# A change to a kernel

A Trainium2 kernel in raw Bass. Each change is traced through the code before it is run; then its result is given, and at the end why.

## The inputs

The reference program's inputs, by name, type and shape:

~~~text
L0_attn_hidden_states: float32 [1, 1024, 256]
L0_attn_q_proj_w: float32 [3072, 256]
L0_attn_kv_a_proj_w: float32 [128, 256]
L0_attn_kv_a_ln_w: float32 [64]
L0_attn_kv_b_proj_w: float32 [4096, 64]
L0_attn_o_proj_w: float32 [256, 2048]
L0_ffn_router_weight: float32 [64, 256]
L0_ffn_gate_up_proj: float32 [64, 256, 192]
L0_ffn_down_proj: float32 [64, 96, 256]
L1_attn_w_f: float32 [256, 256]
L1_attn_w_i: float32 [256, 256]
L1_attn_w_v: float32 [256, 256]
L1_attn_w_q: float32 [256, 256]
L1_attn_w_ro: float32 [256, 256]
L1_attn_w_aux: float32 [256, 256]
L1_attn_w_up: float32 [256, 256]
L1_attn_w_gate: float32 [256, 256]
L1_attn_w_down: float32 [256, 256]
L1_attn_init_state: float32 [256]
L1_ffn_router_w: float32 [256, 8]
L1_ffn_w1: float32 [8, 256, 1024]
L1_ffn_w2: float32 [8, 512, 256]
L1_ffn_w_gate: float32 [256, 1024]
L1_ffn_w_up: float32 [256, 1024]
L1_ffn_w_down: float32 [1024, 256]
~~~

## The kernel

This version passes the check below. Parts that the changes do not touch are left out, as marked.

~~~python
import concourse.bass as bass
from concourse import mybir
from contextlib import ExitStack
P = 128
T, HID = 1024, 256
TILES = T // P
HC = HID // P
HEADS, NOPE, ROPE, VDIM, RANK = 16, 128, 64, 128, 64
QDIM = NOPE + ROPE
PAIRS = HEADS // 2
LN_EPS, RMS_EPS = 1e-5, 1e-6
BANK = 512
MASKED = -1e30
E0, TOP0, CAP, I0 = 64, 8, 128, 96
SLOTS = E0 * CAP
E1, TOP1, I1, SH = 8, 2, 512, 1024
QUAD = 4
# ... lines 18 to 23 stand in the diff
          w_mix, router1, w1, w2, sh_gate, sh_up, sh_down, out):
    f32, f32r, bf16, i32, u32 = (mybir.dt.float32, mybir.dt.float32r, mybir.dt.bfloat16,
                                 mybir.dt.int32, mybir.dt.uint32)
    ALU, ACT, AX = mybir.AluOpType, mybir.ActivationFunctionType, mybir.AxisListType
    ctx = ExitStack()
    with ctx:
        def sb(name, shape, dt=f32):
            return ctx.enter_context(nc.sbuf_tensor(name, shape, dt))
        def sem(name):
            return ctx.enter_context(nc.semaphore(name))
        def carve(area):
            at = [0]
            def cut(*dims):
# ... lines 37 to 39 left out
                piece = area[:, at[0]:at[0] + n]
                at[0] += n
                if len(dims) == 2:
                    piece = piece.rearrange("p (a b) -> p a b", a=dims[0])
                elif len(dims) == 3:
# ... lines 45 to 47 left out
        area1 = sb("area1", [P, HEADS * T])
# ... lines 49 to 53 left out
        ident = sb("ident", [P, P])
        ident_bf = sb("ident_bf", [P, P], bf16)
        causal = sb("causal", [P, P], bf16)
        minus_half = sb("minus_half", [P, TILES])
        x_in = cutA2(TILES, HID)
        prob_rows = [area2[:, 2048 + 1024 * m:3072 + 1024 * m] for m in range(6)] + [
            area4[:, 1024 + 1024 * m:2048 + 1024 * m] for m in range(ROWS_KEPT - 6)]
# ... lines 61 to 63 left out
        xT_hi = sb("xT_hi", [P, HC, T], f32r)
        xT_lo = sb("xT_lo", [P, HC, T], f32r)
        wkv_a = cutA3(HC, P)
        lnw = sb("lnw", [P, RANK])
        wkb = cutA3(HEADS, RANK)
# ... lines 69 to 73 left out
        weff_lo = sb("weff_lo", [P, 2, HC, P], f32r)
        wvo = cutA3(HEADS * HID)
        qT = area1
        q_hi = sb("q_hi", [P, 2, P], f32r)
        q_lo = sb("q_lo", [P, 2, P], f32r)
        q_his = [q_hi[:]] + [weff_hi[:, u] for u in range(2)]
        q_los = [q_lo[:]] + [weff_lo[:, u] for u in range(2)]
        ms = sb("ms", [P, TILES])
        rms = sb("rms", [P, TILES])
# ... lines 83 to 91 stand in the diff
        sgd = sb("sgd", [P, 2, BANK])
        ctxT = sgd
        zeros_bf = sb("zeros_bf", [P, HID], bf16)
        stats = sb("stats", [P, 6])
        mv = sb("mv", [P, 2, 2])
        rstd = sb("rstd", [P, 2])
        x1 = sb("x1", [P, TILES, HID])
        zero_rows = area4[:, 6144 - T:]
        cutB4b = carve(area4[:, 1024:])
        router0 = sb("router0", [P, HC, E0])
        earlier = sb("earlier", [P, P], bf16)
        ones_bf = sb("ones_bf", [P, P], bf16)
        iota_e = sb("iota_e", [P, E0])
        spare = cutB4(TILES, TOP0)
        x1T = sb("x1T", [P, HC, P])
        logits = cutB4(E0)
        left = cutB4(E0)
# ... lines 109 to 111 left out
        chosen = sb("chosen", [P, TILES, E0], bf16)
        chosen_before = sb("chosen_before", [P, TILES, E0], bf16)
        place = cutB4(E0)
        onehot = wkb.rearrange("p h r -> p (h r)")[:, 0:TOP0 * E0].rearrange("p (a b) -> p a b", a=TOP0)
        placed = wkb.rearrange("p h r -> p (h r)")[:, TOP0 * E0:].rearrange("p (a b) -> p a b", a=TOP0)
# ... lines 117 to 148 left out
        x3T_hi, x3T_lo = xT_hi, xT_lo
        shw_hi, shw_lo = (k[:].rearrange("p (u m c n) -> p u m c n", u=2, m=2, c=HC) for k in (kT_hi, kT_lo))
        hs = cutD3(SC, BANK)
        cutE3 = carve(area3[:, TILES * HID + HC * T:])
        xd, xdT = cutE3(2, HID), cutE3(2, HC, P)
        hd, hdT = cutE3(BANK), cutE3(2, BANK)
# ... lines 155 to 177 left out
        result = area1[:, TILES * TOP1 * HID:TILES * (TOP1 + 1) * HID].rearrange("p (t n) -> p t n", t=TILES)
        xd_d = nc.dram_tensor("xd_d", (BLOCKS * P, HID), f32).ap()
        yd_d = nc.dram_tensor("yd_d", (BLOCKS * P, HID), f32).ap()
        xe_d = nc.dram_tensor("xe_d", (SLOTS + T * TOP0, HID), f32).ap()
        ye_d = nc.dram_tensor("ye_d", (SLOTS, HID), f32).ap()
        banks = [ctx.enter_context(nc.psum_tensor(f"scores{u}", [P, 2 * BANK], f32)) for u in range(2)]
        pT = [ctx.enter_context(nc.psum_tensor(f"probsT_ps{u}", [P, BANK], f32)) for u in range(2)]
        misc = ctx.enter_context(nc.psum_tensor("misc_ps", [P, BANK], f32))
# ... lines 186 to 194 stand in the diff
        consts, made = sem("consts"), sem("made")
        x_split, kv_ready, sq_done, keys_done, kT_ps, k_split, lat_split = (
            sem(n) for n in ("x_split", "kv_ready", "sq_done", "keys_done", "kT_ps", "k_split", "lat_split"))
        weff_ps, weff_f32, weff_split, wvo_ps, wvo_done, qT_ps, qT_done = (
            sem(n) for n in ("weff_ps", "weff_f32", "weff_split", "wvo_ps", "wvo_done", "qT_ps", "qT_done"))
        q_half, q_split, scores_ready, max_ready, probs_ready = (
            sem(n) for n in ("q_half", "q_split", "scores_ready", "max_ready", "probs_ready"))
        pT_ps, hi_done, lo_done, ctx_step, ctx_copied, rinv_done, out_ready, out_read = (
            sem(n) for n in ("pT_ps", "hi_done", "lo_done", "ctx_step", "ctx_copied", "rinv_done", "out_ready",
                             "out_read"))
# ... lines 205 to 207 left out
        block = ctx.enter_context(nc.Block())
        zeroed, ld_router0, x1T_psd, x1T_done, logits_done, logits_read, chosen_done, place_done, place_read, send_done = (
            sem(n) for n in ("zeroed", "ld_router0", "x1T_psd", "x1T_done", "logits_done", "logits_read", "chosen_done",
                             "place_done", "place_read", "send_done"))
# ... lines 212 to 238 left out
        rec_ps = [[half[0], half[1], half[2]], [half[3], pT[0], pT[1]]]
        passed = sem("passed")
        shw_half, shw_split, x3T_half, x3T_split = (sem(n) for n in ("shw_half", "shw_split", "x3T_half", "x3T_split"))
        x1_flat = x1[:].rearrange("p t n -> p (t n)")
# ... lines 243 to 274 left out
            return TILES + (t if isinstance(t, int) and t < 2 else 2 * t - 2)
        def rank3(t):
            return TILES + (2 * t + 3 if not isinstance(t, int) or t < TILES - 2 else TILES + t)
        def tile_of(G):
            return G // SETS
        def blocks_to(G):
            q, g = divmod(G, SETS)
            return SETS * q * (q + 1) // 2 + g * (q + 1)
# ... lines 283 to 292 stand in the diff
            for G in range(GROUPS + 2):
                for i in range(QUAD):
                    body(G, i, QUAD * G + i)
        @block.sync
        def _(sp):
            sp.dma_start(xT_in[:], xT.rearrange("(c p) t -> p c t", p=P)).then_inc(ld_xT, 16)
            sp.dma_start(wkv_a[:], wkv_aT.rearrange("(c p) n -> p c n", p=P)).then_inc(ld_kv, 16)
            sp.dma_start(wkb[:], wkv_b.rearrange("(h a p) r -> a p h r", a=2, p=P)[0]).then_inc(ld_head[0], 16)
            sp.dma_start(lnw[:], bass.AP(kv_ln.tensor, 0, [[0, P], [1, RANK]])).then_inc(ld_head[1], 16)
            wq_v = wq.rearrange("(h d) n -> d h n", d=QDIM)
            wr_v = wq_ropeT.rearrange("(c p) (h r) -> p c h r", p=P, h=HEADS)
# ... lines 304 to 322 left out
            sp.dma_start(router0[:], router0T.rearrange("(c p) e -> p c e", p=P)).then_inc(ld_router0, 16)
# ... lines 324 to 344 left out
            sp.wait_ge(pT_ps, blocks_to(GROUPS))
# ... lines 346 to 361 left out
            with sp.Fori(1, E0 // RING) as i:
# ... lines 363 to 365 left out
            sp.wait_ge(ye_ps, E0)
# ... lines 367 to 392 left out
        @block.gpsimd
        def _(pool):
            pool.memset(ident[:], 0.0).then_inc(made, 1)
            pool.memset(causal[:], 0.0).then_inc(made, 1)
# ... lines 397 to 399 left out
            pool.affine_select(out=ident[:], in_=ident[:], compare_op=ALU.not_equal, fill=1.0, base=0,
                               pattern=[[-1, P]], channel_multiplier=1).then_inc(made, 1)
            pool.affine_select(out=causal[:], in_=causal[:], compare_op=ALU.is_ge, fill=MASKED, base=0,
                               pattern=[[-1, P]], channel_multiplier=1).then_inc(made, 1)
            pool.wait_ge(made, 6)
            pool.tensor_copy(ident_bf[:], ident[:]).then_inc(consts, 1)
# ... lines 406 to 412 left out
            pool.iota(iota_e[:], pattern=[[1, E0]], base=0, channel_multiplier=0,
# ... lines 414 to 424 left out
            def split_q(m):
                qt, h = divmod(2 * m, HEADS)
                two = qT[:, h * T:(h + 2) * T].rearrange("p (h t) -> p h t", h=2)[:, :, qt * P:(qt + 1) * P]
                if m >= 3:
                    pool.wait_ge(scores_ready, 2 * (m - 3) + 2)
                pool.tensor_copy(q_his[m % 3], two).then_inc(q_half, 1)
                pool.wait_ge(q_half, m + 1)
                pool.tensor_tensor(q_los[m % 3], two, q_his[m % 3].bitcast(f32), ALU.subtract).then_inc(q_split, 1)
            def rstd_of(k, s=0):
                pool.wait_ge(var_done, k + 1)
                pool.tensor_tensor(rstd[:, s:s + 1], mv[:, s, 1:2], minus_half[:, 0:1], ALU.pow).then_inc(rstd_done, 1)
            def send(t, k):
                pool.wait_ge(send_done, t + 1)
                pool.indirect_dma_start(xe_d, bass.IndirectOffsetOnAxis(send_i[:, t, k:k + 1], 0),
                                        x1[:, t, :], None).then_inc(sent[k % 2], 16)
            pool.wait_ge(qT_done, HEADS)
            for m in range(3):
                split_q(m)
            def pool_slot(G, i, n):
                if n % 2 == 0 and n // 2 + 3 < TILES * PAIRS:
                    split_q(n // 2 + 3)
                t, at = divmod(n - 2 * HEADS, HEADS)
                if t == 0 and at == 0:
# ... lines 448 to 456 stand in the diff
                if first == 0:
                    if past(t, 2):
                        pool.wait_ge(combined, t - 1)
                    pool.sem_inc(passed, 1)
                    pool.tensor_copy(fetch_now[:, u, :], fetch_flat[:, bass.ds(t * TOP0, TOP0)]).then_inc(gath_idx, 1)
                    hold(pool, gath_idx, t + 1)
                for k in range(first, behind):
                    pool.indirect_dma_start(gathered[:, u, k, :], None, ye_d,
# ... lines 465 to 467 left out
            for u in range(RING // 2):
                pool.wait_ge(st_ye[u], 16 * E0 // RING)
# ... lines 470 to 472 left out
            rstd_of(rank2(0), 0)
            fetch(1, 1, part, TOP0)
            def roots_and_rows(t, u):
                if before(t, TILES - 2):
                    fetch(t + 2, u, 0, part)
                if before(t, TILES - 1):
                    rstd_of(rank2(t + 1), 0)
                if before(t, TILES - 2):
                    fetch(t + 2, u, part, TOP0)
                if past(t, 1):
                    rstd_of(rank3(t - 1), 1)
            steps_two(pool, roots_and_rows)
            rstd_of(rank3(TILES - 1), 1)
            pool.wait_ge(slots1_ready, 1)
            for t in range(TILES):
                for k in range(TOP1):
                    pool.indirect_dma_start(xd_d, bass.IndirectOffsetOnAxis(slot1[:, t, k:k + 1], 0),
                                            x1[:, t, :], None).then_inc(sent1, 16)
# ... lines 491 to 496 left out
            for t in range(TILES):
                rstd_of(3 * TILES + t, t % 2)
        @block.scalar
        def _(act):
            act.wait_ge(kv_ready, 1)
            act.activation(sq[:], banks[1][:].rearrange("p (t n) -> p t n", t=TILES)[:, :, 0:RANK],
                           ACT.Square).then_inc(sq_done, 1)
            def weff_copy(h, u):
                act.wait_ge(weff_ps, h + 1)
                act.copy(weff[:, u, :, 0:RANK],
                         pT[u][:, 0:HC * RANK].rearrange("p (c r) -> p c r", c=HC)).then_inc(weff_f32, 1)
            def q_copy(h, u):
                hold(act, qT_ps, h + 1)
                act.activation(qT[:, bass.ds(h * T, T)], banks[u][:], ACT.Copy,
                               scale=float(QDIM) ** -0.5).then_inc(qT_done, 1)
            weff_copy(0, 0)
            weff_copy(1, 1)
            q_copy(0, 0)
            with act.Fori(1, PAIRS) as j:
                weff_copy(2 * j, 0)
                q_copy(2 * j - 1, 1)
                weff_copy(2 * j + 1, 1)
# ... lines 519 to 541 stand in the diff
                    act.wait_ge(out_ready, QUAD * (G - 1))
                act.copy(ctxT[:, G % 2, :], ctx_ps[:]).then_inc(ctx_copied, 1)
            def copy_x1T(t):
# ... lines 545 to 564 stand in the diff
            act.activation(weight[:], weight[:], ACT.Exp).then_inc(exp0, 1)
            def expert_act(e, u):
                b = u % 2
                act.wait_ge(gu_ready, e + 1)
                act.activation(sg[:, b, :], half[b][0:I0, 0:P], ACT.Silu).then_inc(silu_done, 1)
            ye_v = ye_d.rearrange("(e p) n -> p e n", p=P)
            def expert_out(e, u):
                act.wait_ge(ye_ps, e + 1)
                if past(e, RING) and u % 2 == 0:
                    act.wait_ge(st_ye[u // 2], turn(e, u) - 16)
                act.copy(ye[:, u, :], half[2 + u % 2][:, 0:HID]).then_inc(ye_done, 1)
# ... lines 576 to 582 left out
            with act.Fori(1, E0 // RING - 1) as i:
# ... lines 584 to 586 left out
            for e in range(E0 - RING, E0):
                if e + 1 < E0:
                    expert_act(e + 1, (e + 1) % RING)
                expert_out(e, e % RING)
            def copy_x2T(t, u):
                act.wait_ge(x2T_psd, t + 1)
                act.copy(x2T[:, u], x1T_ps_c).then_inc(x2T_done, 1)
                hold(act, x2_done, t + 1)
                act.activation(x1_flat[:, bass.ds(t * HID, HID)], x2[:, u, :], ACT.Copy).then_inc(x2T_done, 1)
# ... lines 596 to 619 left out
            for b in range(2):
                act.wait_ge(x3T_ps, b + 1)
                act.copy(x3T[:, 0, b * BANK:(b + 1) * BANK], half[b]).then_inc(x3T_done, 1)
            def round_weights(n):
# ... lines 624 to 626 left out
                for m, w in enumerate((sh_g, sh_u)):
                    act.copy(shw_hi[:, n % 2, m], w[:, :, k * P:(k + 1) * P]).then_inc(shw_half, 1)
# ... lines 629 to 631 left out
            for b in range(2):
                for c in range(HC):
                    act.copy(x3T_hi[:, c, b * BANK:(b + 1) * BANK],
                             x3T[:, c, b * BANK:(b + 1) * BANK]).then_inc(x3T_half, 1)
# ... lines 636 to 638 left out
            def shared_act(b):
                for n in range(b * SC, (b + 1) * SC):
# ... lines 641 to 643 left out
                    act.activation(sgd[:, n % 2, :], half[n % 2], ACT.Silu).then_inc(gs_silu, 1)
# ... lines 645 to 647 left out
            def block_act(i, u):
# ... lines 649 to 651 left out
                act.activation(sgd[:, u, :], half[2 * u], ACT.Silu).then_inc(sgd_done, 1)
            def block_T(i, u):
# ... lines 654 to 656 left out
                act.copy(xdT[:, u], x1T_ps_c).then_inc(xdT_done, 1)
            def block_out(i, u):
# ... lines 659 to 661 left out
                act.copy(yd[:, u, :], acc[:, 0:HID]).then_inc(yd_done, 1)
# ... lines 663 to 684 left out
        @block.vector
        def _(dve):
            dve.wait_ge(ld_xT, 16)
            dve.tensor_copy(xT_hi[:], xT_in[:]).then_inc(x_split, 1)
            dve.wait_ge(x_split, 1)
            dve.tensor_tensor(xT_lo[:], xT_in[:], xT_hi[:].bitcast(f32), ALU.subtract).then_inc(x_split, 1)
            def split_weff(h, u, i):
# ... lines 692 to 697 left out
                dve.tensor_tensor(weff_lo[:, u], weff[:, u], weff_hi[:, u].bitcast(f32),
                                  ALU.subtract).then_inc(weff_split, 1)
# ... lines 700 to 702 left out
            kv_ps = banks[1][:].rearrange("p (t n) -> p t n", t=TILES)
            dve.wait_ge(sq_done, 1)
            dve.tensor_reduce(ms[:], sq[:], AX.X, ALU.add).then_inc(dve_step, 1)
# ... lines 706 to 715 left out
            dve.wait_ge(kT_ps, 1)
            dve.tensor_copy(kT_hi[:], banks[1][:]).then_inc(k_split, 1)
            dve.wait_ge(k_split, 1)
            dve.tensor_tensor(kT_lo[:], banks[1][:], kT_hi[:].bitcast(f32), ALU.subtract).then_inc(k_split, 1)
            wvo_copy(0)
            with dve.Fori(1, PAIRS) as j:
                split_weff(2 * j, 0, j)
                split_weff(2 * j + 1, 1, j)
# ... lines 724 to 735 stand in the diff
            def add_head(n):
                t, h = divmod(n, HEADS)
                s, k = stat_of(n)
                dve.wait_ge(out_ready, n + 1)
                if h == 0:
                    dve.wait_ge(ld_x, 16)
                    dve.wait_ge(rinv_done, n // QUAD + 1)
                else:
                    dve.wait_ge(out_read, n)
                dve.scalar_tensor_tensor(x1[:, t, :], out_ps, rinv[:, s, k:k + 1], x1[:, t, :] if h else x_in[:, t, :],
                                         ALU.mult, ALU.add).then_inc(out_read, 1)
# ... lines 747 to 752 left out
            def normalise(k, src, dst, s=0):
                dve.wait_ge(rstd_done, k + 1)
                return dve.tensor_scalar(dst, src, mv[:, s, 0:1], rstd[:, s:s + 1], ALU.subtract, ALU.mult)
            def layernorm(k, src, dst, eps):
                variance(k, src, eps)
                return normalise(k, src, dst)
            def attention_variance(t):
                dve.wait_ge(out_read, (t + 1) * HEADS)
                variance(t, x1[:, t, :], LN_EPS)
            def finish_tile(t):
# ... lines 763 to 772 stand in the diff
                link(dve.max(top_v[:, t, :], logits))
                link(dve.max_index(top_i[:, t, :], top_v[:, t, :], logits))
                link(dve.match_replace(left, top_v[:, t, :], logits, -3e38))
                link(dve.tensor_tensor(chosen[:, t, :], logits, left, ALU.not_equal))
                if t + 1 < TILES:
                    link(dve.tensor_tensor(chosen_before[:, t + 1, :], chosen_before[:, t, :], chosen[:, t, :], ALU.add))
                else:
                    dve.sem_inc(route_step, 1)
                dve.tensor_copy(top_f[:, t, :], top_i[:, t, :]).then_inc(chosen_done, 1)
            def assign(t):
                link = chain(dve, route_step, 13 * t + 5)
                dve.wait_ge(place_read, t + 1)
                dve.wait_ge(chosen_done, t + 1)
                shape = [P, TOP0, E0]
# ... lines 787 to 789 left out
                link(dve.tensor_tensor(placed, onehot, place.unsqueeze(1).broadcast_to(shape), ALU.mult))
                yield
                link(dve.tensor_reduce(place8[:, t, :], placed, AX.X, ALU.add))
# ... lines 793 to 795 left out
                link(dve.tensor_tensor(slot_t[:], slot[:, t, :], spare[:, t, :], ALU.subtract))
                link(dve.tensor_tensor(slot_t[:], slot_t[:], valid[:, t, :], ALU.mult))
                link(dve.tensor_copy(fetch_i[:, t, :], slot[:, t, :]))
                dve.tensor_tensor(send_i[:, t, :], slot_t[:], spare[:, t, :], ALU.add).then_inc(send_done, 1)
                yield
            dve.wait_ge(keys_done, TILES + 1)
            dve.wait_ge(qT_ps, HEADS)
            dve.tensor_copy(latent[:, :, 0:RANK], keys[:, :, 0:RANK]).then_inc(lat_split, 1)
            row_max(0)
# ... lines 805 to 841 stand in the diff
            read_place(TILES - 1)
            for part in places[TILES - 1]:
                pass
            link = chain(dve, route_step, 13 * TILES)
            shape = [P, TILES, TOP0]
            dve.tensor_tensor(weight[:], top_v, top_v[:, :, 0:1].broadcast_to(shape), ALU.subtract).then_inc(exp0, 1)
            dve.wait_ge(exp0, 2)
            link(dve.tensor_reduce(wsum[:], weight[:], AX.X, ALU.add))
# ... lines 850 to 852 left out
            def copy_xeT(e, u):
# ... lines 854 to 856 left out
                dve.tensor_copy(xeT[:, u % 2], pT[u % 2][:, 0:HID].rearrange("p (c n) -> p c n", c=HC)).then_inc(xeT_done, 1)
            def gated(e, u):
# ... lines 859 to 861 left out
                dve.tensor_tensor(hT[:, u % 2, :], sg[:, u % 2, :], half[u % 2][0:I0, P:2 * P], ALU.mult).then_inc(h_done, 1)
# ... lines 863 to 868 left out
            with dve.Fori(1, E0 // RING - 1) as i:
# ... lines 870 to 872 left out
            for e in range(E0 - RING, E0):
                if e + 2 < E0:
                    copy_xeT(e + 2, (e + 2) % RING)
                if e + 1 < E0:
# ... lines 877 to 915 left out
            def add_mix(t, u):
# ... lines 917 to 920 left out
                dve.tensor_tensor(y[:], acc[:, 0:HID], x1_flat[:, bass.ds(t * HID, HID)], ALU.add).then_inc(mix_read, 1)
# ... lines 922 to 942 left out
            for b in range(2):
                dve.wait_ge(x3T_ps, b + 3)
                dve.tensor_copy(x3T[:, 1, b * BANK:(b + 1) * BANK], half[2 + b]).then_inc(x3T_done, 1)
            def split_weights(n):
                k = n % SC
                dve.wait_ge(shw_half, 2 * n + 2)
                for m, w in enumerate((sh_g, sh_u)):
                    ins = dve.tensor_tensor(shw_lo[:, n % 2, m], w[:, :, k * P:(k + 1) * P],
                                            shw_hi[:, n % 2, m].bitcast(f32), ALU.subtract)
                ins.then_inc(shw_split, 1)
            def split_x3(b):
                for c in range(HC):
                    part = slice(b * BANK, (b + 1) * BANK)
                    dve.wait_ge(x3T_half, HC * b + c + 1)
                    dve.tensor_tensor(x3T_lo[:, c, part], x3T[:, c, part], x3T_hi[:, c, part].bitcast(f32),
                                      ALU.subtract).then_inc(x3T_split, 1)
            def shared_gated(b, c):
                n = b * SC + c
                dve.wait_ge(gs_silu, n + 1)
                dve.tensor_tensor(hs[:, c, :], sgd[:, n % 2, :], half[2 + n % 2], ALU.mult).then_inc(hs_done, 1)
# ... lines 963 to 977 left out
            dve.tensor_tensor(weight1[:, :, 0:1], tv1[:, :, 1:2], tv1[:, :, 0:1], ALU.subtract).then_inc(tanh1, 1)
# ... lines 979 to 991 left out
            link(dve.tensor_copy(pl1[:], acc[:, 0:(TILES + 1) * E1].rearrange("p (t e) -> p t e", e=E1)))
# ... lines 993 to 995 left out
            link(dve.tensor_reduce(nblk[:], blk_cmp[:], AX.X, ALU.add))
            link(dve.tensor_tensor_scan(blk_end[:], ones_e[:], nblk[:], 0.0, ALU.mult, ALU.add))
            link(dve.tensor_tensor(blk_start[:], blk_end[:], nblk[:], ALU.subtract))
# ... lines 999 to 1003 left out
            link(dve.tensor_reduce(sl1[:], oh1[:], AX.X, ALU.add))
# ... lines 1005 to 1008 left out
            link(dve.tensor_reduce(owner[:], own_cmp[:], AX.X, ALU.add))
# ... lines 1010 to 1013 left out
            def add_shared(t):
                dve.wait_ge(sh_ready, t + 1)
                dve.tensor_tensor(shared[:, t, :], pT[t % 2][:, 0:HID], x1[:, t, :], ALU.add).then_inc(sh_read, 1)
# ... lines 1017 to 1022 left out
            def block_gated(i, u):
# ... lines 1024 to 1026 left out
                dve.tensor_tensor(hd, sgd[:, u, :], half[2 * u + 1], ALU.mult).then_inc(hd_done, 1)
            def block_hT(i, u):
# ... lines 1029 to 1031 left out
                dve.tensor_copy(hdT[:, u, :], pT[u][:]).then_inc(hdT_done, 1)
# ... lines 1033 to 1069 left out
        @block.tensor
        def _(pe):
            def product3(out_ap, lhs, rhs, start, stop):
                (lh, ll), (rh, rl) = lhs, rhs
                pe.matmul(out_ap, lh, rh, start=start, stop=False)
                pe.matmul(out_ap, lh, rl, start=False, stop=False)
                return pe.matmul(out_ap, ll, rh, start=False, stop=stop)
            pe.wait_ge(ld_xT, 16)
            pe.wait_ge(ld_kv, 16)
            for t in range(TILES):
                for c in range(HC):
                    last = pe.matmul(banks[1][:, t * P:(t + 1) * P], xT_in[:, c, t * P:(t + 1) * P], wkv_a[:, c, :],
                                     start=c == 0, stop=c == HC - 1)
            last.then_inc(kv_ready, 1)
            def absorb(h, u, i):
# ... lines 1085 to 1087 left out
                for c in range(HC):
                    last = pe.matmul(pT[u][:, c * RANK:(c + 1) * RANK], wq_h[:, u, c * P:(c + 1) * P],
# ... lines 1090 to 1095 left out
            def project_q(h, u):
# ... lines 1097 to 1099 left out
                for b in range(2):
                    for c in range(HC):
                        last = product3(banks[u][:, b * BANK:(b + 1) * BANK],
                                        (weff_hi[:, u, c, :], weff_lo[:, u, c, :]),
                                        (xT_hi[:, c, b * BANK:(b + 1) * BANK], xT_lo[:, c, b * BANK:(b + 1) * BANK]),
# ... lines 1105 to 1112 left out
            for t in range(TILES):
                last = pe.transpose(banks[1][:, t * P:(t + 1) * P], keys[:, t, :], ident[:])
            last.then_inc(kT_ps, 1)
            pe.wait_ge(k_split, 2)
            with pe.Fori(1, PAIRS) as j:
                absorb(2 * j, 0, j)
                project_q(2 * j - 1, 1)
                absorb(2 * j + 1, 1, j)
                project_q(2 * j, 0)
            project_q(HEADS - 1, 1)
# ... lines 1123 to 1150 stand in the diff
                pe.wait_ge(hi_done, b + 1)
                if k == 0:
                    if G:
# ... lines 1154 to 1162 stand in the diff
                if n:
                    pe.wait_ge(out_read, n)
                h = n % HEADS
                pe.matmul(out_ps, ctxT[:, G % 2, i * P:(i + 1) * P], wvo[:, h * HID:(h + 1) * HID],
# ... lines 1167 to 1216 stand in the diff
            route(TILES - 1)
            pe.wait_ge(logits_read, TILES)
            count_places(TILES - 1)
            def transpose_rows(e, u):
                pe.wait_ge(ld_xe[u // 2], turn(e, u))
                if past(e, 2):
                    pe.wait_ge(xeT_done, e - 1)
                for c in range(HC):
                    last = pe.transpose(pT[u % 2][:, c * P:(c + 1) * P], xe[:, u, c * P:(c + 1) * P], ident[:])
                last.then_inc(xeT_ps, 1)
            def gate_up(e, u):
# ... lines 1228 to 1232 left out
                for part in range(2):
                    for c in range(HC):
                        last = pe.matmul(half[b][0:I0, part * P:(part + 1) * P],
# ... lines 1236 to 1238 left out
            def down(e, u):
# ... lines 1240 to 1244 left out
                pe.matmul(half[2 + b][:, 0:HID], hT[:, b, :], dn_w[:, u, :], start=True, stop=True).then_inc(ye_ps, 1)
# ... lines 1246 to 1252 left out
            with pe.Fori(1, E0 // RING - 1) as i:
# ... lines 1254 to 1257 left out
            for e in range(E0 - RING, E0):
                if e + 2 < E0:
                    transpose_rows(e + 2, (e + 2) % RING)
                if e + 1 < E0:
                    gate_up(e + 1, (e + 1) % RING)
                down(e, e % RING)
            def transpose_x2(t, u):
                pe.wait_ge(x2_done, t + 1)
                for c in range(HC):
                    last = pe.transpose(misc[:, c * P:(c + 1) * P], x2[:, u, c * P:(c + 1) * P], ident[:])
                last.then_inc(x2T_psd, 1)
            def project(t, u, part):
                bank = rec_ps[u][part]
                for m in range(2):
                    for r in range(HC):
                        o = m * HC * P + r * P
                        for c in range(HC):
                            last = pe.matmul(bank[:, o:o + P], w_c[:, 2 * part + m, c, r * P:(r + 1) * P],
                                             x2T[:, u, c, :], start=c == 0, stop=c == HC - 1)
                last.then_inc((fi_ready, vq_ready, ug_ready)[part], 1)
            def mix(t, u):
# ... lines 1279 to 1282 left out
                for m, src in enumerate((readout, local)):
                    for c in range(HC):
                        last = pe.matmul(acc[:, 0:HID], src[:, u, c, :], wo_c[:, m, c, :], start=m + c == 0,
# ... lines 1286 to 1288 left out
            pe.wait_ge(ye_done, E0)
# ... lines 1290 to 1304 left out
            for c in range(HC):
                for t in range(TILES):
                    last = pe.transpose(half[2 * c + t // 4][:, t % 4 * P:(t % 4 + 1) * P],
                                        x1[:, t, c * P:(c + 1) * P], ident[:])
# ... lines 1309 to 1318 left out
            def shared_in(b, k):
# ... lines 1320 to 1325 left out
                block = slice(b * BANK, (b + 1) * BANK)
                for m, bank in enumerate((half[n % 2], half[2 + n % 2])):
                    for c in range(HC):
                        last = product3(bank, (shw_hi[:, n % 2, m, c, :], shw_lo[:, n % 2, m, c, :]),
                                        (x3T_hi[:, c, block], x3T_lo[:, c, block]), c == 0, c == HC - 1)
                last.then_inc(gs_ready, 1)
            def shared_out(b):
                pe.wait_ge(hs_done, (b + 1) * SC)
                for q in range(4):
                    if 4 * b + q >= 2:
                        pe.wait_ge(sh_read, 4 * b + q - 1)
                    for k in range(SC):
                        last = pe.matmul(pT[q % 2][:, 0:HID], hs[:, k, q * P:(q + 1) * P], sh_d[:, k, :],
# ... lines 1339 to 1344 left out
            pe.matmul(acc[:, 0:n], ones_bf[:], cb1[:, 0:TILES, :].rearrange("p t e -> p (t e)"), start=True, stop=False)
            pe.matmul(acc[:, 0:n], earlier[:], ch1[:].rearrange("p t e -> p (t e)"), start=False, stop=True)
            pe.matmul(acc[:, n:n + E1], ones_bf[:], cb1[:, TILES, :], start=True, stop=True).then_inc(pl1_ready, 1)
# ... lines 1348 to 1350 left out
            def block_T(i, u):
# ... lines 1352 to 1354 left out
                for c in range(HC):
                    last = pe.transpose(misc[:, c * P:(c + 1) * P], xd[:, u, c * P:(c + 1) * P], ident[:])
# ... lines 1357 to 1359 left out
            def block_in(i, u):
# ... lines 1361 to 1365 left out
                for part in range(2):
                    for c in range(HC):
                        last = pe.matmul(half[2 * u + part], xdT[:, u, c, :],
# ... lines 1369 to 1371 left out
            def block_hT(i, u):
# ... lines 1373 to 1375 left out
                for c in range(I1 // P):
                    last = pe.transpose(pT[u][:, c * P:(c + 1) * P], hd[:, c * P:(c + 1) * P], ident[:])
                last.then_inc(hdT_ps, 1)
            def block_out(i, u):
# ... lines 1380 to 1384 left out
                for c in range(I1 // P):
                    last = pe.matmul(acc[:, 0:HID], hdT[:, u, c * P:(c + 1) * P],
# ... lines 1387 to 1414 left out
def kernel(**inputs):
# ... lines 1416 to 1422 left out
    laid_out = {
# ... lines 1424 to 1426 left out
        "wq_ropeT": wq.reshape(HEADS, QDIM, HID)[:, NOPE:].transpose(2, 0, 1).reshape(HID, HEADS * ROPE),
# ... lines 1428 to 1454 left out
~~~

## The check

Each version is built for the chip and then run in the instruction-level simulator with its race detector on. The run must end, and the outputs must be finite and agree with the reference within bounds. A version can fail by a data race, a semaphore race, a deadlock, NaN or inf, wrong values, a read of memory that it has not written, or a refusal by the build. The simulator fills memory that was never written with NaN and refuses most reads of bytes that still belong to an earlier tile.

## Change 1, to the kernel above

~~~diff
--- before.py
+++ after.py
@@ -18,6 +18,7 @@
 SETS = HEADS // QUAD
 GROUPS = TILES * SETS
 ROWS_KEPT = 10
+SHORT = 64
 BLOCKS = T * TOP1 // P + E1 - 1
 ZEROINGS = SLOTS // T + -(-BLOCKS * P // (T // 2))
 def build(nc, x, xT, wq, wq_ropeT, wkv_aT, kv_ln, wkv_b, woT, router0T, gate_up0, down0, w_in, init_state,
@@ -83,9 +84,9 @@
         latent = xT_hi[:, 1].rearrange("p (t r) -> p t r", t=TILES)
         kT_hi = sb("kT_hi", [P, T], f32r)
         kT_lo = sb("kT_lo", [P, T], f32r)
-        neg_max = sb("neg_max", [P, 2])
-        pT_hi = [xT_hi[:, 0, u * BANK:(u + 1) * BANK] for u in range(2)]
-        pT_lo = [xT_lo[:, 0, u * BANK:(u + 1) * BANK] for u in range(2)]
+        neg_max = sb("neg_max", [P, 4])
+        pT_hi = [xT_hi[:, 0, 0:BANK], xT_hi[:, 0, BANK:], xT_lo[:, 1, 0:BANK]]
+        pT_lo = [xT_lo[:, 0, 0:BANK], xT_lo[:, 0, BANK:], xT_lo[:, 1, BANK:]]
         rsum = sb("rsum", [P, 3, QUAD])
         rinv = sb("rinv", [P, 3, QUAD])
         y = sb("y", [P, HID])
@@ -186,9 +187,6 @@
         acc = ctx.enter_context(nc.psum_tensor("acc_ps", [P, BANK], f32))
         ctx_ps = misc
         out_ps = acc[:, 0:HID]
-        x1T_ps = acc[:, HID:2 * HID]
-        place_ps = acc[:, HID:HID + E0]
-        logits_ps = acc[:, HID:HID + E0]
         half = [banks[u][:, b * BANK:(b + 1) * BANK] for u in range(2) for b in range(2)]
         ld_x, ld_xT, ld_kv = (sem(n) for n in ("ld_x", "ld_xT", "ld_kv"))
         ld_head = [sem(f"ld_head{u}") for u in range(2)]
@@ -283,10 +281,46 @@
         def steps_at(G, place):
             if not 0 <= G < GROUPS:
                 return []
-            n = tile_of(G) + 1
-            return [k for k in range(n + 1) if k * 8 // (n + 1) == place]
+            n = tile_of(G) + 3
+            return [k for k in range(n) if k * 8 // n == place]
+        def blocks_at(G, place):
+            return [blocks_to(G) + k for k in steps_at(G, place) if k <= tile_of(G)]
+        route_places = {(2, 6): "rows", (3, 0): "logits", (3, 4): "place"}
+        def route_at(G, place):
+            return route_places.get((G % SETS, place)) if SETS + 2 <= G < GROUPS else None
+        tenants = []
+        for G in range(GROUPS + 1):
+            for spot in range(8):
+                if route_at(G, spot):
+                    tenants.append((route_at(G, spot), tile_of(G) - 1))
+                tenants += [("block", b) for b in blocks_at(G - 1, spot)]
+        tenants += [(what, TILES - 1) for what in route_places.values()]
+        def seat(what, n):
+            return tenants.index((what, n))
+        def seat_of(what, n):
+            return pT[seat(what, n) % 2]
         def row_of(n):
+            if n < SHORT:
+                return prob_rows[n % 20 // 2][:, n % 2 * BANK:(n % 2 + 1) * BANK]
             return prob_rows[n % ROWS_KEPT]
+        def row_before(n):
+            if n < SHORT:
+                return n - 20
+            if n < SHORT + ROWS_KEPT:
+                return max(m for m in range(SHORT) if m % 20 // 2 == n % ROWS_KEPT)
+            return n - ROWS_KEPT
+        def score_bank(n):
+            if n < SHORT:
+                return half[n % 4]
+            return banks[n % 2][:]
+        def heads_before(n):
+            if n < SHORT:
+                return n - 3
+            return SHORT - 2 * (SHORT + 1 - n) if n < SHORT + 2 else n - 1
+        def heads_at(n):
+            if n + 4 < SHORT:
+                return [n + 4]
+            return [n + 2] if SHORT <= n + 2 < TILES * HEADS else []
         def stat_of(n):
             return n // QUAD % 3, n % QUAD
         def head_slots(body):
@@ -448,9 +482,10 @@
                     pool.wait_ge(zeroed, 16 * ZEROINGS)
                 if 0 <= t < TILES - 1 and (t < TILES - 2 and at % 2 or t == TILES - 2 and at < TOP0):
                     send(t, at // 2 if t < TILES - 2 else at)
-                if G >= SETS + 1 and G % SETS == 1 and i == QUAD - 1:
+                if SETS + 2 <= G < GROUPS and (G % SETS, i) == (2, 0):
                     rstd_of(tile_of(G) - 1)
             head_slots(pool_slot)
+            rstd_of(TILES - 1)
             for k in range(TOP0):
                 send(TILES - 1, k)
             def fetch(t, u, first, behind):
@@ -519,23 +554,22 @@
                 q_copy(2 * j, 0)
             q_copy(HEADS - 1, 1)
             def exp_probs(n):
-                qt, u = n // HEADS, n % 2
-                L = (qt + 1) * P
+                L = (n // HEADS + 1) * P
                 act.wait_ge(max_ready, n + 1)
-                if n == 2:
+                if n == 4:
                     act.wait_ge(lat_split, 2)
-                if n >= ROWS_KEPT:
-                    act.wait_ge(pT_ps, blocks_to((n - ROWS_KEPT) // QUAD + 1))
+                if row_before(n) >= 0:
+                    act.wait_ge(pT_ps, blocks_to(row_before(n) // QUAD + 1))
                 if n >= 3 * QUAD:
                     act.wait_ge(rinv_done, n // QUAD - 2)
                 s, k = stat_of(n)
-                act.activation(row_of(n)[:, 0:L], banks[u][:, 0:L], ACT.Exp, bias=neg_max[:, u:u + 1],
+                act.activation(row_of(n)[:, 0:L], score_bank(n)[:, 0:L], ACT.Exp, bias=neg_max[:, n % 4:n % 4 + 1],
                                accum_out=rsum[:, s, k:k + 1]).then_inc(probs_ready, 1)
             def copy_hi(b):
                 act.wait_ge(pT_ps, b + 1)
-                if b >= 2:
-                    act.wait_ge(ctx_step, b - 1)
-                act.activation(pT_hi[b % 2], pT[b % 2][:], ACT.Copy).then_inc(hi_done, 1)
+                if b >= 3:
+                    act.wait_ge(ctx_step, b - 2)
+                act.activation(pT_hi[b % 3], seat_of("block", b)[:], ACT.Copy).then_inc(hi_done, 1)
             def copy_ctx(G):
                 act.wait_ge(ctx_step, blocks_to(G + 1))
                 if G >= 2:
@@ -545,20 +579,19 @@
                 act.wait_ge(x1T_psd, t + 1)
                 if t:
                     act.wait_ge(logits_done, t)
-                act.copy(x1T[:], x1T_ps.rearrange("p (c n) -> p c n", c=HC)).then_inc(x1T_done, 1)
-            exp_probs(0)
-            exp_probs(1)
+                act.copy(x1T[:], seat_of("rows", t)[:, 0:HID].rearrange("p (c n) -> p c n", c=HC)).then_inc(x1T_done, 1)
+            for n in range(4):
+                exp_probs(n)
             def act_slot(G, i, n):
                 for place in (2 * i, 2 * i + 1):
-                    for k in steps_at(G - 1, place):
-                        if k <= tile_of(G - 1):
-                            copy_hi(blocks_to(G - 1) + k)
+                    if route_at(G, place) == "rows":
+                        copy_x1T(tile_of(G) - 1)
+                    for b in blocks_at(G - 1, place):
+                        copy_hi(b)
                 if i == QUAD - 1 and 0 <= G - 1 < GROUPS:
                     copy_ctx(G - 1)
-                if n + 2 < TILES * HEADS:
-                    exp_probs(n + 2)
-                if G >= SETS + 2 and G % SETS == 2 and i == 2:
-                    copy_x1T(tile_of(G) - 1)
+                for m in heads_at(n):
+                    exp_probs(m)
             head_slots(act_slot)
             copy_x1T(TILES - 1)
             act.wait_ge(exp0, 1)
@@ -724,12 +757,13 @@
                 wvo_copy(j)
             def row_max(n):
                 dve.wait_ge(scores_ready, n + 1)
-                dve.tensor_reduce(neg_max[:, n % 2:n % 2 + 1], banks[n % 2][:, 0:(n // HEADS + 1) * P], AX.X, ALU.max,
+                dve.tensor_reduce(neg_max[:, n % 4:n % 4 + 1], score_bank(n)[:, 0:(n // HEADS + 1) * P], AX.X, ALU.max,
                                   negate=True).then_inc(max_ready, 1)
             def copy_lo(b):
                 dve.wait_ge(pT_ps, b + 1)
                 dve.wait_ge(hi_done, b + 1)
-                dve.tensor_tensor(pT_lo[b % 2], pT[b % 2][:], pT_hi[b % 2].bitcast(f32), ALU.subtract).then_inc(lo_done, 1)
+                dve.tensor_tensor(pT_lo[b % 3], seat_of("block", b)[:], pT_hi[b % 3].bitcast(f32),
+                                  ALU.subtract).then_inc(lo_done, 1)
             def invert(G):
                 dve.wait_ge(probs_ready, QUAD * (G + 1))
                 dve.reciprocal(rinv[:, G % 3, :], rsum[:, G % 3, :]).then_inc(rinv_done, 1)
@@ -763,10 +797,10 @@
                 normalise(t, x1[:, t, :], x1[:, t, :]).then_inc(x1_done, 1)
             def read_place(t):
                 dve.wait_ge(place_done, t + 1)
-                dve.tensor_copy(place, place_ps).then_inc(place_read, 1)
+                dve.tensor_copy(place, seat_of("place", t)[:, 0:E0]).then_inc(place_read, 1)
             def read_logits(t):
                 dve.wait_ge(logits_done, t + 1)
-                dve.tensor_copy(logits, logits_ps).then_inc(logits_read, 1)
+                dve.tensor_copy(logits, seat_of("logits", t)[:, 0:E0]).then_inc(logits_read, 1)
             def choose(t):
                 link = chain(dve, route_step, 13 * t)
                 dve.wait_ge(logits_read, t + 1)
@@ -805,37 +839,39 @@
             dve.wait_ge(lat_split, 1)
             dve.tensor_tensor(latent[:, :, RANK:], keys[:, :, 0:RANK], latent[:, :, 0:RANK].bitcast(f32),
                               ALU.subtract).then_inc(lat_split, 1)
-            row_max(1)
+            for n in range(1, 4):
+                row_max(n)
             places = [assign(t) for t in range(TILES)]
             def dve_slot(G, i, n):
-                for k in steps_at(G - 1, 2 * i):
-                    if k <= tile_of(G - 1):
-                        copy_lo(blocks_to(G - 1) + k)
-                if n + 2 < TILES * HEADS:
-                    row_max(n + 2)
-                for k in steps_at(G - 1, 2 * i + 1):
-                    if k <= tile_of(G - 1):
-                        copy_lo(blocks_to(G - 1) + k)
+                behind = n - 1 - 2 * QUAD
+                if 0 <= behind < TILES * HEADS:
+                    add_head(behind)
+                t, at = tile_of(G) - 1, (G % SETS, i)
+                if SETS + 2 <= G <= GROUPS + 2:
+                    if at == (2, 0):
+                        attention_variance(t)
+                    if at == (2, 2):
+                        finish_tile(t)
+                    if at == (3, 1):
+                        read_logits(t)
+                for b in blocks_at(G - 1, 2 * i):
+                    copy_lo(b)
+                for m in heads_at(n):
+                    row_max(m)
+                for b in blocks_at(G - 1, 2 * i + 1):
+                    copy_lo(b)
                 if i == 1 and 0 <= G - 1 < GROUPS:
                     invert(G - 1)
-                t = tile_of(G) - 1
-                if t >= 0 and (G % SETS, i) == (2, 3):
-                    read_logits(t)
-                if t >= 0 and (G % SETS, i) == (3, 1):
-                    read_place(t)
-                if 0 <= G - 2 < GROUPS:
-                    add_head(QUAD * (G - 2) + i)
-                if t < 0:
-                    return
-                if (G % SETS, i) == (1, QUAD - 1):
-                    attention_variance(t)
-                if (G % SETS, i) == (2, 0):
-                    finish_tile(t)
-                if (G % SETS, i) == (2, QUAD - 1):
-                    choose(t)
-                if G % SETS == 3 and i in (1, 2):
-                    next(places[t])
+                if SETS + 2 <= G < GROUPS:
+                    if at == (3, 1):
+                        choose(t)
+                    if at == (3, 2):
+                        read_place(t)
+                    if at in ((3, 2), (3, 3)):
+                        next(places[t])
             head_slots(dve_slot)
+            add_head(TILES * HEADS - 1)
+            attention_variance(TILES - 1)
             finish_tile(TILES - 1)
             read_logits(TILES - 1)
             choose(TILES - 1)
@@ -1123,28 +1159,40 @@
             pe.wait_ge(weff_f32, HEADS)
             pe.wait_ge(wvo_done, PAIRS)
             def scores(n):
-                qt, u = n // HEADS, n % 2
+                bank = score_bank(n)
                 pe.wait_ge(q_split, n // 2 + 1)
-                if n >= 2:
-                    pe.wait_ge(probs_ready, n - 1)
-                q = q_his[n // 2 % 3][:, u, :], q_los[n // 2 % 3][:, u, :]
-                L = (qt + 1) * P
+                if heads_before(n) > 0:
+                    pe.wait_ge(probs_ready, heads_before(n))
+                q = q_his[n // 2 % 3][:, n % 2, :], q_los[n // 2 % 3][:, n % 2, :]
+                L = (n // HEADS + 1) * P
                 for b in range(0, L, BANK):
                     w = min(BANK, L - b)
                     diag = b + w == L
-                    last = product3(banks[u][:, b:b + w], q, (kT_hi[:, b:b + w], kT_lo[:, b:b + w]), True, not diag)
+                    last = product3(bank[:, b:b + w], q, (kT_hi[:, b:b + w], kT_lo[:, b:b + w]), True, not diag)
                     if diag:
-                        last = pe.matmul(banks[u][:, L - P:L], ident_bf[:], causal[:], start=False, stop=True)
+                        last = pe.matmul(bank[:, L - P:L], ident_bf[:], causal[:], start=False, stop=True)
                 last.then_inc(scores_ready, 1)
+            def take_seat(what, n):
+                at = seat(what, n) - 2
+                if at < 0:
+                    return
+                before_it, k = tenants[at]
+                if before_it == "block":
+                    pe.wait_ge(hi_done, k + 1)
+                    pe.wait_ge(lo_done, k + 1)
+                elif before_it == "rows":
+                    pe.wait_ge(x1T_done, k + 1)
+                elif before_it == "logits":
+                    pe.wait_ge(logits_read, k + 1)
+                else:
+                    pe.wait_ge(place_read, k + 1)
             def transpose_probs(G, k):
                 b = blocks_to(G) + k
                 pe.wait_ge(probs_ready, QUAD * (G + 1))
-                if b >= 2:
-                    pe.wait_ge(hi_done, b - 1)
-                    pe.wait_ge(lo_done, b - 1)
+                take_seat("block", b)
                 for i in range(QUAD):
-                    last = pe.transpose(pT[b % 2][:, i * P:(i + 1) * P], row_of(QUAD * G + i)[:, k * P:(k + 1) * P],
-                                        ident[:])
+                    last = pe.transpose(seat_of("block", b)[:, i * P:(i + 1) * P],
+                                        row_of(QUAD * G + i)[:, k * P:(k + 1) * P], ident[:])
                 last.then_inc(pT_ps, 1)
             def context(G, k):
                 b = blocks_to(G) + k
@@ -1154,9 +1202,9 @@
                         pe.wait_ge(ctx_copied, G)
                     else:
                         pe.wait_ge(lat_split, 2)
-                pe.matmul(ctx_ps[:], latent[:, k, :], pT_hi[b % 2], start=k == 0, stop=False)
+                pe.matmul(ctx_ps[:], latent[:, k, :], pT_hi[b % 3], start=k == 0, stop=False)
                 pe.wait_ge(lo_done, b + 1)
-                pe.matmul(ctx_ps[:], latent[:, k, :], pT_lo[b % 2], start=False, stop=k == tile_of(G)).then_inc(ctx_step, 1)
+                pe.matmul(ctx_ps[:], latent[:, k, :], pT_lo[b % 3], start=False, stop=k == tile_of(G)).then_inc(ctx_step, 1)
             def output(n):
                 G, i = divmod(n, QUAD)
                 pe.wait_ge(ctx_copied, G + 1)
@@ -1167,50 +1215,45 @@
                           start=True, stop=True).then_inc(out_ready, 1)
             def transpose_x1(t):
                 pe.wait_ge(x1_done, t + 1)
+                take_seat("rows", t)
                 for c in range(HC):
-                    last = pe.transpose(x1T_ps[:, c * P:(c + 1) * P], x1[:, t, c * P:(c + 1) * P], ident[:])
+                    last = pe.transpose(seat_of("rows", t)[:, c * P:(c + 1) * P], x1[:, t, c * P:(c + 1) * P], ident[:])
                 last.then_inc(x1T_psd, 1)
             def route(t):
                 pe.wait_ge(ld_router0, 16)
                 pe.wait_ge(x1T_done, t + 1)
+                take_seat("logits", t)
                 for c in range(HC):
-                    last = pe.matmul(logits_ps, x1T[:, c, :], router0[:, c, :], start=c == 0, stop=c == HC - 1)
+                    last = pe.matmul(seat_of("logits", t)[:, 0:E0], x1T[:, c, :], router0[:, c, :], start=c == 0, stop=c == HC - 1)
                 last.then_inc(logits_done, 1)
             def count_places(t):
                 pe.wait_ge(chosen_done, t + 1)
+                take_seat("place", t)
+                place_ps = seat_of("place", t)[:, 0:E0]
                 pe.matmul(place_ps, ones_bf[:], chosen_before[:, t, :], start=True, stop=False)
                 pe.matmul(place_ps, earlier[:], chosen[:, t, :], start=False, stop=True).then_inc(place_done, 1)
             pe.wait_ge(qT_done, HEADS)
-            scores(0)
-            scores(1)
+            for n in range(4):
+                scores(n)
             def steps(G, place):
-                for k in steps_at(G, place):
-                    if k <= tile_of(G):
-                        transpose_probs(G, k)
-                    if k:
-                        context(G, k - 1)
+                what = route_at(G, place)
+                if what == "rows":
+                    transpose_x1(tile_of(G) - 1)
+                elif what == "logits":
+                    route(tile_of(G) - 1)
+                elif what == "place":
+                    count_places(tile_of(G) - 1)
+                for k in steps_at(G - 1, place):
+                    if k <= tile_of(G - 1):
+                        transpose_probs(G - 1, k)
+                    if k >= 2:
+                        context(G - 1, k - 2)
             def pe_slot(G, i, n):
-                t = tile_of(G) - 1
-                g = G % SETS
-                if t >= 0 and (g, i) in ((2, 2), (2, 3), (3, 1)):
-                    pe.wait_ge(out_read, QUAD * (G - 2) + i)
-                    if (g, i) == (2, 2):
-                        transpose_x1(t)
-                    elif (g, i) == (2, 3):
-                        route(t)
-                    else:
-                        count_places(t)
-                steps(G - 1, 2 * i)
-                if n + 2 < TILES * HEADS:
-                    scores(n + 2)
-                steps(G - 1, 2 * i + 1)
+                steps(G, 2 * i)
+                for m in heads_at(n):
+                    scores(m)
+                steps(G, 2 * i + 1)
                 if 0 <= G - 2 < GROUPS:
-                    if t >= 0 and (g, i) == (2, 2):
-                        pe.wait_ge(x1T_done, t + 1)
-                    if t >= 0 and (g, i) == (2, 3):
-                        pe.wait_ge(logits_read, t + 1)
-                    if t >= 0 and (g, i) == (3, 1):
-                        pe.wait_ge(place_read, t + 1)
                     output(QUAD * (G - 2) + i)
             head_slots(pe_slot)
             transpose_x1(TILES - 1)
~~~

### Trace

1. Hunks in order.
- SHORT = 64 is added.
- neg_max grows to 4 columns. pT_hi and pT_lo get three buffers, the third in xT_lo[:, 1].
- x1T_ps, place_ps and logits_ps leave `acc`.
- steps_at now uses tile+3 steps. The helpers blocks_at, route_at, tenants, seat, row_of, row_before, score_bank, heads_before and heads_at are new or rewritten.
- Pool: rstd_of moves to (2,0), with a tail call.
- ACT: exp_probs, copy_hi and copy_x1T take new buffers, and the slot order changes.
- DVE: row_max, copy_lo, read_place and read_logits take new sources. dve_slot is reordered and add_head comes one slot later.
- PE: scores, take_seat, transposes, route, count_places and steps change. The inline waits on x1T_done, logits_read and place_read are dropped from pe_slot.

2. Score banks. For n<64, `half[n % 4]` holds L ≤ 512, since head 63 is in tile 3 with L=512. The wait is `probs_ready, n-3`, which covers head n-4, the bank's last user. For n=64, heads_before = 64-2 = 62, covering heads 60 and 61 in half[0] and half[1]. For n=65 it is 64, covering 62 and 63. For n=66 it is 65, covering head 64. The neg_max column n%4 is covered by the same waits. heads_at gives 4..63 at n=0..59, nothing at 60 and 61, and 64 at n=62. Every head is issued once.

3. Query buffers. scores(n+4) at slot n needs split m = n//2+2. The pool issues that at slot n-2 for even n and n-3 for odd n, and m=0..2 up front. No cycle arises here.

4. Probability rows. Head 0 uses prob_rows[0][0:512], head 1 its upper half, head 4 prob_rows[2], where `if n == 4` waits for lat_split. Head 20 waits for head 0's group. Head 64 uses row 4, whose last short user is 49. Head 70 uses row 0, last user 61, and waits pT_ps ≥ blocks_to(16)=40. Those transposes are issued during G=16, while exp(70) is issued at slot 68, G=17. Head 74 waits for 64. What else sits in area2's upper halves at head 1 is in lines left out.

5. Third pT buffer. copy_hi(b) waits ctx_step ≥ b-2, so block b-3 has been consumed by both of its matmuls. copy_lo(b) follows hi_done b+1 and inherits that. Steps run to k=tile+2, and context(k-2) ends at the last block. xT_lo[:, 1] has the right dtype and width, and its projection reads precede qT_done.

6. Output and statistics. output(n) is issued at slot n+8 and waits out_read n, from add_head(n-1), now at the start of DVE slot n+8. That can proceed. At (2,0) of tile t+1 the slot is 16(t+1)+8, behind = 16(t+1)-1, the last head of tile t, so attention_variance has its input. The tail adds head 127. `acc` now holds only out_ps in this phase, and no two engines meet there unordered.

7. Does seat sharing of pT let every tenant be released? Before a tenant two seats later, take_seat makes PE wait for the earlier tenant's reader. For a logits tenant that is `pe.wait_ge(logits_read, k + 1)`. The reader is DVE's read_logits at (3,1), while the logits matmul is at place 0, slot (3,0). What matters is how many blocks fall in places 0 and 1 of that G.

8. Tile 1, G=7: steps_at(6, ·) has n=4, so k=0 lands at place 0 and k=1 at place 2. Seats run logits(0), block k=0, block k=1. The third waits logits_read ≥ 1. DVE slot (3,1) issues read_logits(0) before `for b in blocks_at(G - 1, 2 * i)`, so that trip gets through.

9. Tile 2, G=11: steps_at(10, ·) has n=5. k=0 gives 0, k=1 gives 8//5=1, k=2 gives 16//5=3. blocks_to(10) = 4*2*3//2 + 2*3 = 18, so block 18 is at place 0 and block 19 at place 1. Tenants before logits(1): 18 blocks (0..17), three for tile 0, and rows(1) from G=10 spot 6, or 22 in all. Hence seat("logits",1)=22, block 18 at 23, block 19 at 24.

10. PE in slot (11, 0): steps(11,0) issues route(1), then transpose_probs(10,0). After scores(48), steps(11,1) calls transpose_probs(10,1). take_seat("block", 19) finds tenants[22] = ("logits", 1) and emits `pe.wait_ge(logits_read, 2)`. Only read_logits increments logits_read in the printed code, once per tile, so the value is 1 here.

11. DVE in slot (11, 0): at = (3,0), so read_logits does not run. It issues copy_lo(18), row_max(48), then copy_lo(19) from `blocks_at(G - 1, 2 * i + 1)`. That one waits `pT_ps, 20`. pT_ps counts one per block and is at 19 after block 18. The twentieth increment belongs to block 19's transpose, which PE holds behind logits_read ≥ 2. read_logits(1) lies in DVE slot (11,1), behind copy_lo(19) in the same queue. The Trainium skill's PSUM page calls the VectorE queue strict FIFO, and a wait in the stream holds what follows. The two waits close a cycle.

12. Could something else break it? ACT cannot: copy_hi(19) also waits pT_ps 20, and no ACT line increments pT_ps or logits_read. Pool increments neither. The cycle is independent of timing.

13. Remaining places. The place tenant has the same shape. At G=23, n=8, blocks k=4 and k=5 sit at places 4 and 5. The second waits place_read ≥ 5, while read_place(4) stands after both copy_lo calls in slot (3,2). The rows tenant is free of this, since ACT issues copy_x1T before copy_hi at place 6. Both the logits and the place case would stop the run, the logits one first.

14. Weighing. Bank, row and buffer reuse hold in the printed lines, apart from the unseen contents of area2 in step 4, which would be a possible earlier race. The certain fault is the PE/DVE cycle at G=11: block 19 waits for logits_read 2, and read_logits(1) waits behind block 19's copy. The run is expected to stop there in a deadlock.

Verdict before the run: it deadlocks (chance of passing: 3 in 100).

### Result

The version deadlocked.

~~~text
DeadlockException: Deadlock detected!
simulate(): machine quiescent with 15 timeline(s) still parked — deadlock:
  Core 0: PE waits for DVE, DVE waits for PE.
  The program has branches, so an instruction said to be still to come may never run.
  Core 0: PE is stuck at I-6276 (Matmult, kernel.py:1194): logits_read (Sem146) is 1 and must be >= 2. DVE I-3262 (TensorCopy, kernel.py:803) would add 1, but comes 4 instructions after I-3256, where DVE is stuck; 6 more instructions would add to it.
  Core 0: DVE is stuck at I-3256 (EventSemaphore, just before kernel.py:765): pT_ps (Sem126) is 19 and must be >= 20. PE I-6279 (Matmult, kernel.py:1194) would add 1, but comes 3 instructions after I-6276, where PE is stuck; 124 more instructions would add to it.
  Core 0: PL is stuck at I-503 (TensorCopy, kernel.py:464): scores_ready (Sem123) is 49 and must be >= 50. PE I-6288 (Matmult, kernel.py:1173)
~~~

## Trying a fix

Steps 10 and 11 found this cycle. The PE line's logits_read 1, needing 2, is step 10's wait for block 19; the DVE line's pT_ps 19, needing 20, is copy_lo(19), ahead of read_logits(1). The place read of step 13 needs the same move.

~~~diff
--- before.py
+++ after.py
@@ -853,6 +853,8 @@
                     if at == (2, 2):
                         finish_tile(t)
-                    if at == (3, 1):
+                    if at == (3, 0):
                         read_logits(t)
+                    if at == (3, 2):
+                        read_place(t)
                 for b in blocks_at(G - 1, 2 * i):
                     copy_lo(b)
@@ -866,6 +868,4 @@
                     if at == (3, 1):
                         choose(t)
-                    if at == (3, 2):
-                        read_place(t)
                     if at in ((3, 2), (3, 3)):
                         next(places[t])
~~~

Each read now stands before both copy_lo loops of the slot in which PE issues its matmul. That also covers two blocks in place 0 at G=27 or in place 4 at G=31. Of DVE's work the matmuls need only what comes earlier, such as x1_done for logits and choose in (3, 1) for place. The counts and the route_step order stay. The main risk left is a race over area2 or other unprinted buffers that the deadlock hid. Chance of passing: 86 in 100.

The patched version passed the check.

The run confirms that logits and place now release their seats and that the hidden race the forecast feared does not show; the patched version was not run on a chip. The patch cures both cycles. No run tested the place move alone. It gives up nothing of the change, and the reads can be served where they now stand, since PE issues `route` and `count_places` before the transposes that the slot's `copy_lo` calls await.

## Why change 1 failed

The deciding rule is queue order: each queue holds its later instructions behind an unmet wait, so a reader must stand before any wait on its own queue that needs work which PE issues from the tenant two seats later on. Before the change logits and places sat in `acc`, apart from the pT banks, and PE waited for their readers only after both `steps` calls of the slot, so the transposes that the `copy_lo` calls ahead of the reader awaited were already issued.

A chip would hang too: the Trainium skill's page on debugging hangs names unsatisfiable semaphore waits as a cause.

The trace in hindsight. The verdict before the run was right, and steps 9 to 11 decided it: their counts of blocks, seats and increments hold. Step 13's second cycle also recounts: at G=23 blocks k=4 and k=5 fall in places 4 and 5, and the second needs place_read 5. The failing version stopped before reaching it, and the patched version lacks it because `read_place(t)` now precedes the copies. Step 4 left the contents of area2 open, on left-out lines. The patched version keeps those row helpers, and the simulator met no race there.

To carry over. When several kinds of result rotate through two PSUM banks, check for each tenant that its reader is issued on its own queue before any wait for the tenant two seats later, or for anything that the producing engine issues behind that tenant, and repeat this for every tile size, since the number of blocks per place changes.
